# Ordering and placement of the mean and variance folds in the tensor engine's opening steps

A Trainium2 kernel in raw Bass, reviewed for correctness before it was run.

## The reference

~~~python
import numpy as np
import jax
import jax.numpy as jnp
def _softmax(x, axis=-1):
    return jax.nn.softmax(x, axis=axis)
def _gelu(x):
    return jax.nn.gelu(x, approximate=True)
def _silu(x):
    return jax.nn.silu(x)
def _sigmoid(x):
    return jax.nn.sigmoid(x)
def _layernorm(x, axis=-1, eps=1e-05):
    m = jnp.mean(x, axis=axis, keepdims=True)
    v = jnp.var(x, axis=axis, keepdims=True)
    return (x - m) / jnp.sqrt(v + eps)
def _scatter_add(tgt, idx, src, axis=0):
    return tgt.at[idx].add(src)
def _segment_sum(src, seg, n):
    return jax.ops.segment_sum(src, seg, n)
kernel_name = 'mk_conv_preact_d1_conv_nchw128_r4_14a504'
def setup_inputs(seed: int=0):
    np.random.seed(seed)
    _w = jnp.asarray
    def _rec_inputs():
        import jax
        import jax.numpy as jnp
        _gk = jax.random.key(seed)
        x = -0.0003957 + 1 * jax.random.normal(jax.random.fold_in(_gk, 1), (32, 32, 56, 56), jnp.float32)
        return x
    x = _rec_inputs()
    def _L0_conv_setup():
        import jax, jax.numpy as jnp
        import numpy as np
        DILATED_KS = (7, 7)
        SCALING = 1.0
        GROUPS = 1
        STRIDE = (1, 1)
        PADDING = (3, 3)
        def construct_kernel(weight, P):
            Hk, Wk = DILATED_KS
            lim_h, lim_w = (Hk // 2, Wk // 2)
            O, Cg, K = weight.shape
            ph = jnp.clip(P[0] * SCALING, -lim_h, lim_h) + lim_h
            pw = jnp.clip(P[1] * SCALING, -lim_w, lim_w) + lim_w
            ih = jnp.floor(ph).astype(jnp.int32)
            iw = jnp.floor(pw).astype(jnp.int32)
            rh = ph - ih
            rw = pw - iw
            cidx = jnp.broadcast_to(jnp.arange(Cg)[:, None], (Cg, K))
            kern = jnp.zeros((O, Cg, Hk, Wk), dtype=weight.dtype)
            corners = [(0, 0, (1 - rh) * (1 - rw)), (0, 1, (1 - rh) * rw), (1, 0, rh * (1 - rw)), (1, 1, rh * rw)]
            for di, dj, frac in corners:
                kern = kern.at[:, cidx, ih + di, iw + dj].add(weight * frac[None], mode='drop')
            return kern
        key = jax.random.key(seed)
        k1, k2, k3, k4 = jax.random.split(key, 4)
        x = jax.random.normal(k1, (32, 32, 56, 56), dtype=jnp.float32)
        weight = jax.random.normal(k2, (32, 32, 9), dtype=jnp.float32) * 0.05
        P = jax.random.normal(k3, (2, 32, 9), dtype=jnp.float32)
        bias = jax.random.normal(k4, (32,), dtype=jnp.float32) * 0.05
        return {'x': x, 'weight': weight, 'P': P, 'bias': bias}
    _L0_conv_all = _L0_conv_setup()
    _L0_conv_in = {k: v for k, v in _L0_conv_all.items() if k in ('weight', 'P', 'bias')}
    del _L0_conv_all
    return {'x': x, 'L0_conv_weight': _L0_conv_in['weight'], 'L0_conv_P': _L0_conv_in['P'], 'L0_conv_bias': _L0_conv_in['bias']}
def reference(x, L0_conv_weight, L0_conv_P, L0_conv_bias):
    import jax
    import jax.numpy as jnp
    def _L0_conv_ref(x, weight, P, bias):
        import jax, jax.numpy as jnp
        import numpy as np
        DILATED_KS = (7, 7)
        SCALING = 1.0
        GROUPS = 1
        STRIDE = (1, 1)
        PADDING = (3, 3)
        def construct_kernel(weight, P):
            Hk, Wk = DILATED_KS
            lim_h, lim_w = (Hk // 2, Wk // 2)
            O, Cg, K = weight.shape
            ph = jnp.clip(P[0] * SCALING, -lim_h, lim_h) + lim_h
            pw = jnp.clip(P[1] * SCALING, -lim_w, lim_w) + lim_w
            ih = jnp.floor(ph).astype(jnp.int32)
            iw = jnp.floor(pw).astype(jnp.int32)
            rh = ph - ih
            rw = pw - iw
            cidx = jnp.broadcast_to(jnp.arange(Cg)[:, None], (Cg, K))
            kern = jnp.zeros((O, Cg, Hk, Wk), dtype=weight.dtype)
            corners = [(0, 0, (1 - rh) * (1 - rw)), (0, 1, (1 - rh) * rw), (1, 0, rh * (1 - rw)), (1, 1, rh * rw)]
            for di, dj, frac in corners:
                kern = kern.at[:, cidx, ih + di, iw + dj].add(weight * frac[None], mode='drop')
            return kern
        kern = construct_kernel(weight, P)
        out = jax.lax.conv_general_dilated(x, kern, window_strides=STRIDE, padding=[(PADDING[0], PADDING[0]), (PADDING[1], PADDING[1])], dimension_numbers=('NCHW', 'OIHW', 'NCHW'), feature_group_count=GROUPS)
        return out + bias[None, :, None, None]
    def _gn(v, G=32, eps=1e-05):
        B_, C_, H_, W_ = v.shape
        g = v.reshape(B_, G, C_ // G, H_, W_)
        m = jnp.mean(g, axis=(2, 3, 4), keepdims=True)
        s = jnp.var(g, axis=(2, 3, 4), keepdims=True)
        return ((g - m) / jnp.sqrt(s + eps)).reshape(v.shape)
    def _ln_c(v, eps=1e-06):
        m = jnp.mean(v, axis=1, keepdims=True)
        s = jnp.var(v, axis=1, keepdims=True)
        return (v - m) / jnp.sqrt(s + eps)
    def _ln_t(v, eps=1e-05):
        m = jnp.mean(v, axis=-1, keepdims=True)
        s = jnp.var(v, axis=-1, keepdims=True)
        return (v - m) / jnp.sqrt(s + eps)
    def _to_tokens(v):
        B_, C_, H_, W_ = v.shape
        return v.reshape(B_, C_, H_ * W_).transpose(0, 2, 1)
    def _from_tokens(t, like):
        B_, C_, H_, W_ = like.shape
        return t.transpose(0, 2, 1).reshape(B_, C_, H_, W_)
    x = x + _L0_conv_ref(_gn(x), L0_conv_weight, L0_conv_P, L0_conv_bias)
    return x
_drawn_inputs = setup_inputs
def setup_inputs(seed=0):
    import zlib
    import numpy as np
    out = dict(_drawn_inputs(seed))
    spreads = {}
    factors = {}
    for name, (base, spread) in spreads.items():
        noise = np.random.default_rng([zlib.crc32(name.encode()), seed]).standard_normal(out[name].shape)
        drawn = base * np.exp(spread * noise) if base else spread * noise
        out[name] = jnp.asarray(drawn.astype(out[name].dtype))
    for name, factor in factors.items():
        out[name] = (out[name] * factor).astype(out[name].dtype)
    return out
~~~

## The kernel before

This version failed with a data race:

~~~text
PsumBankConflict: PSUM bank conflict (core 0): DVE READ(ps_stat) and the earlier PE WRITE(ps_stat) both use PSUM bank 7, partitions 0-31, and nothing orders them: the earlier instruction is PE instruction #282 and engine DVE is only synchronized with PE instructions through #281. Two engines may not access one 2048-byte PSUM bank within the same 32-partition quadrant at the same time, reads included and whether or not their bytes overlap (here partitions 0-63 on PE and 0-127 on DVE): the bank is one single-ported RAM per partition and the hardware does not arbitrate. On trn2 the NEFF runs to completion and NRT reports TRAINIUM_NC_ERROR_TYPE_PSUM_COLLISION (NRT_EXEC_COMPLETED_WITH_ERR, code 1004), a colliding read can return corrupted data and a colliding Activation or DVE write is mostly dropped; measured for every pairing of a PE write, an Activation read or write and a DVE read or write in one block, clean across quadrants and across banks. Order the two with a semaphore wait, or put them on different banks. (neuron-cc's scheduler fences such pairs, in a pass concourse does not run; Tile serializes the accesses to each PSUM bank.)
Prior Instruction I-2812 :  PE Matmult wait:S[negmean_ready]>=3 out=[dt.float32@ps_stat_set+2:[[512, 64], [1, 2]]] in=[dt.float32@moments_set+2:[[4, 128], [1, 2]], dt.float32@eye_set:[[128, 128], [1, 64]]] start_tensor_calc=True stop_tensor_calc=True tile_size=(128, 64) tile_position=(0, 0) 
[cut]
~~~

~~~python
import concourse.bass as bass
from concourse import mybir
from contextlib import ExitStack
BATCH, CH, SIDE = 32, 32, 56
TAPS = 7
POINTS = 9
GROUPS = 4
ROWS = SIDE // GROUPS
PER = 2
UNITS = BATCH // PER
PLANE = ROWS * SIDE
PAD = TAPS // 2
WPAD = 64
QW = SIDE // 4
QS = QW + 1
N = PER * ROWS * QW
SLOTS = ROWS + 1
XLINES = PER * SLOTS
HALF = 64
X_SCALE = 256.0
W_SCALE = 2048.0
EPS = 1e-5
RING = 4
WINDOW = (2, 1, 0, 3)
STREAMS = [(1, 1), (1, 0), (1, 2), (0, 1), (0, 0), (0, 2), (2, 1), (2, 0), (2, 2)]
NS = len(STREAMS)
BATCHES = [(0, 1), (1, 2), (3, 1), (4, 2), (6, 1), (7, 2)]
THIRDS = 3
DIFFS = 4
NORMS = 2
OUTS = 7
NEWTON = 5
DMA = 16
LOAD = PER * GROUPS * DMA
SHIFTS = GROUPS * DMA
CHUNKS = 3
CP = CH * CHUNKS
def build(nc, x, weight, P, bias, out):
    fp32 = mybir.dt.float32
    fp16 = mybir.dt.float16
    i32 = mybir.dt.int32
    ALU = mybir.AluOpType
    ACT = mybir.ActivationFunctionType
    AX = mybir.AxisListType
    ctx = ExitStack()
    with ctx:
        def sb(name, shape, dt):
            return ctx.enter_context(nc.sbuf_tensor(name, shape, dt))
        def ps(name, shape):
            return ctx.enter_context(nc.psum_tensor(name, shape, fp32))
        def sem(name):
            return ctx.enter_context(nc.semaphore(name))
        xraw = sb("xraw", [128, RING * PER, PLANE], fp32)
        junk = sb("junk", [128, 2, PER, PLANE], fp16)
        moments = sb("moments", [128, 2 * PER], fp32)
        ssq = moments[:, 0:PER]
        xsum = moments[:, PER:2 * PER]
        negmean = sb("negmean", [128, PER], fp32)
        var = sb("var", [128, PER], fp32)
        rinv = sb("rinv", [128, PER], fp32)
        rtmp = sb("rtmp", [128, PER], fp32)
        scale = sb("scale", [128, PER], fp32)
        offset = sb("offset", [128, PER], fp32)
        xn = sb("xn", [128, 2, 2, XLINES, WPAD // 2], fp32)
        d = sb("d", [128, 2, XLINES, WPAD // 2], fp32)
        e = sb("e", [128, 3, 2, XLINES, QS], fp32)
        xs = sb("xs", [128, 2, NS, 2, SLOTS, QS, PER], fp16)
        xb = sb("xb", [128, 2, NS, 2, SLOTS, QS, PER], fp16)
        m11 = sb("m11", [128, N], fp32)
        eo = sb("eo", [128, N, 2], fp32)
        part = sb("part", [128, 2, N, 2], fp32)
        result = sb("result", [128, 2, PER * PLANE], fp32)
        wnat = sb("wnat", [CH, CH * POINTS], fp32)
        pts = sb("pts", [CP, 2, CHUNKS], fp32)
        offs = sb("offs", [CP, 24], fp32)
        hat = sb("hat", [CP, CHUNKS, 24], fp32)
        ident = sb("ident", [CH, CH], fp32)
        eye = sb("eye", [128, 128], fp32)
        own = sb("own", [CP, CH], fp32)
        diag = sb("diag", [CP, CHUNKS, 16, CH], fp32)
        cols = sb("cols", [CP, CHUNKS, 8, CH], fp32)
        kern = sb("kern", [128, 4, 2, 2, HALF], fp32)
        sums4 = sb("sums4", [128, 5, 2, 2, HALF], fp32)
        w = sb("w", [128, 2, NS, 2, 2, HALF], fp16)
        wmax = sb("wmax", [CH, 1], fp32)
        srow = sb("srow", [1, 5], fp32)
        scales = sb("scales", [128, 3], fp32)
        biascol = sb("biascol", [128, 1], fp32)
        ones = sb("ones", [1, 128], fp32)
        unused = sb("unused", [1, 1], fp32)
        zeros = sb("zeros", [128, 512], fp16)
        ps_eo = ps("ps_eo", [128, 2, 512])
        ps_x = ps("ps_x", [128, 2, 512])
        ps_y = ps("ps_y", [128, 2, 512])
        ps_s = ps("ps_s", [128, 512])
        ps_stat = ps("ps_stat", [128, 512])
        var_ps = ps_stat[:, 0:PER]
        mean_ps = ps_stat[:, PER:2 * PER]
        first_image = sem("first_image")
        x_loaded = [sem(f"x_loaded_{r}") for r in range(RING)]
        stored = [sem("stored_even"), sem("stored_odd")]
        weights_loaded = sem("weights_loaded")
        points_loaded = sem("points_loaded")
        bias_loaded = sem("bias_loaded")
        shifted = [[sem(f"shifted_{'even' if par == 0 else 'odd'}_{b}") for b in range(THIRDS)] for par in range(2)]
        sum_ready = sem("sum_ready")
        negmean_ready = sem("negmean_ready")
        ssq_ready = sem("ssq_ready")
        folded = sem("folded")
        var_ready = sem("var_ready")
        rinv_ready = sem("rinv_ready")
        newton = sem("newton")
        normalised = sem("normalised")
        last_group_normalised = sem("last_group_normalised")
        differenced = sem("differenced")
        hi_ready = sem("hi_ready")
        lo_ready = sem("lo_ready")
        conv_done = sem("conv_done")
        m11_ready = sem("m11_ready")
        seeded = sem("seeded")
        combined = sem("combined")
        eye_built = sem("eye_built")
        own_built = sem("own_built")
        offs_built = sem("offs_built")
        ones_built = sem("ones_built")
        ident_built = sem("ident_built")
        zeros_built = sem("zeros_built")
        xn_zeroed = sem("xn_zeroed")
        ends_zeroed = sem("ends_zeroed")
        edges_zeroed = sem("edges_zeroed")
        hats = sem("hats")
        diag_ready = sem("diag_ready")
        cols_ready = sem("cols_ready")
        weights_turned = sem("weights_turned")
        wmax_ready = sem("wmax_ready")
        wmax_row = sem("wmax_row")
        srow_step = sem("srow_step")
        scales_in_psum = sem("scales_in_psum")
        scales_ready = sem("scales_ready")
        kern_in_psum = sem("kern_in_psum")
        kern_ready = sem("kern_ready")
        filt_summed = sem("filt_summed")
        whi_ready = sem("whi_ready")
        wlo_ready = sem("wlo_ready")
        marked = sem("marked")
        block = ctx.enter_context(nc.Block())
        def image(r, m):
            return xraw[:, r * PER + m, :]
        def dram_rows(t, u, m, g):
            return t[bass.ds(u * PER + m, 1), :, GROUPS - 1 - g::GROUPS, :].rearrange("m c n w -> (m c) n w")
        def fetch(queue, u, r, m, g):
            early = isinstance(u, int) and u == 0 and m == 0
            queue.dma_start(image(r, m)[32 * g:32 * g + 32, :].rearrange("c (n w) -> c n w", w=SIDE),
                            dram_rows(x, u, m, g)).then_inc(first_image if early else x_loaded[r], DMA)
        def loaded(r, nth):
            return LOAD * nth + (LOAD // PER if r == 0 else LOAD)
        def mean_fold(u):
            return 2 * u + 1
        def var_fold(u):
            return 2 * u + 2
        def put(queue, u, par, m, g):
            queue.dma_start(dram_rows(out, u, m, g),
                            result[32 * g:32 * g + 32, par, PLANE * m:PLANE * (m + 1)].rearrange(
                                "c (n w) -> c n w", w=SIDE)).then_inc(stored[par], DMA)
        def last_store(queue, first):
            for m in range(PER):
                queue.wait_ge(combined, OUTS * UNITS - 1 + m)
                for g in (first, first + 2):
                    put(queue, UNITS - 1, (UNITS - 1) % 2, m, g)
        def width(s):
            return QS - 1 if STREAMS[s] in ((1, 1), (1, 2), (2, 1), (2, 2)) else QS
        def stream(s, par, count):
            i, j = STREAMS[s]
            if j != 1:
                return e[:, i].rearrange("p s (m n) q -> p s m (n q)", m=PER)
            src = xn[:, par, 0] if i == 1 else d[:, i // 2]
            return src[:, :, 1:2 * width(s):2].rearrange("p (m n) q -> p m n q", m=PER)
        def halves(par, n, s, count):
            if count == 1:
                return xs[:, par, s, n, :, 0:width(s)].rearrange("p n q m -> p m n q")
            return xs[:, par, s:s + count, n].rearrange("p s n q m -> p s m (n q)")
        def both(ap, step):
            return bass.AP(tensor=ap.tensor, offset=ap.offset, ap=[ap.ap[0], [step, 2], *ap.ap[1:]])
        def bank(s):
            if s in (0, 3):
                return ps_s[:, 0:N]
            if s == 6:
                return ps_eo[:, 1, 0:N]
            return {1: ps_eo, 4: ps_x, 7: ps_y}[s - (s % 3 == 2)][:, (s % 3) - 1, 0:N]
        def pair_of(t):
            return t[:, :, 0:N].rearrange("p k n -> p n k")
        def two_phases(flat, k):
            return flat.rearrange("p (n k) -> p n k", k=4)[:, :, k::2]
        SUMS = [((1, 2), 0, 1), ((3, 4), 3, 3)]
        PURE = [(0, 4), (1, 7)]
        def filters(n):
            if n == 0:
                return sums4[:, 4:5], slice(0, 1)
            if n == 1:
                return sums4[:, 0:2], slice(1, 3)
            if n == 2:
                return sums4[:, 2:4], slice(3, 7, 3)
            if n == 3:
                return kern[:, 0::2], slice(4, 6)
            return kern[:, 1::2], slice(7, 9)
        FILTER_STEPS = 5
        FILTER_OF = (1, 2, 2, 3, 4, 4, 3, 5, 5)
        def flat(ap):
            return ap.rearrange("p s a b c -> p s (a b c)")
        @block.sync
        def _(sp):
            def load(u, r, groups=range(GROUPS)):
                for m in range(PER):
                    for g in groups:
                        fetch(sp, u, r, m, g)
            def store(u, par):
                sp.wait_ge(combined, OUTS * u + OUTS)
                for m in range(PER):
                    for g in range(GROUPS):
                        put(sp, u, par, m, g)
            load(0, 0, (0, 1))
            load(1, 1)
            sp.dma_start(biascol[:, :], bias.rearrange("(a c b) -> a c b", a=1, b=1)
                         .broadcast_to([GROUPS, CH, 1])).then_inc(bias_loaded, DMA)
            load(2, 2)
            load(3, 3)
            with sp.Fori(0, UNITS // RING - 1) as it:
                for h in range(RING):
                    u = it * RING + h
                    sp.wait_ge(seeded, 2 * u + 2)
                    sp.wait_ge(last_group_normalised, NORMS * u + NORMS)
                    load(u + RING, h)
                    store(u, h % 2)
            for u in range(UNITS - RING, UNITS - 1):
                store(u, u % 2)
            last_store(sp, 0)
            for par in range(2):
                sp.wait_ge(stored[par], LOAD * (UNITS // 2))
        @block.scalar
        def _(act):
            for m in range(PER):
                for g in (2, 3):
                    fetch(act, 0, 0, m, g)
            act.wait_ge(ones_built, 1)
            act.activation(unused[:, :], ones[:, 0:1], ACT.Abs_reciprocal_sqrt)
            def sums(u, r, nth):
                if isinstance(u, int) and u == 0:
                    act.wait_ge(first_image, LOAD // PER)
                else:
                    act.wait_ge(x_loaded[r], loaded(r, nth))
                    act.wait_ge(folded, mean_fold(u - 1))
                for m in range(PER):
                    if m and isinstance(u, int) and u == 0:
                        act.wait_ge(x_loaded[r], loaded(r, nth))
                    last = act.activation(junk[:, r % 2, m, :], image(r, m), ACT.Identity, accum_out=xsum[:, m:m + 1])
                last.then_inc(sum_ready, 1)
            def squares(u, r):
                act.wait_ge(negmean_ready, u + 1)
                if not isinstance(u, int) or u > 0:
                    act.wait_ge(folded, var_fold(u - 1))
                for m in range(PER):
                    last = act.activation(junk[:, r % 2, m, :], image(r, m), ACT.Square, bias=negmean[:, m:m + 1],
                                          accum_out=ssq[:, m:m + 1])
                last.then_inc(ssq_ready, 1)
            def root(u):
                act.wait_ge(var_ready, u + 1)
                act.activation(rinv[:, :], var[:, :], ACT.Abs_reciprocal_sqrt).then_inc(rinv_ready, 1)
            def normalise(u, r, first=False):
                act.wait_ge(newton, NEWTON * (u + 1))
                if not first:
                    act.wait_ge(differenced, DIFFS * (u - 1))
                    act.wait_ge(hi_ready, NS * (u - 1))
                    act.wait_ge(lo_ready, NS * (u - 1))
                for m in range(PER):
                    act.activation(xn[0:96, r % 2, :, SLOTS * m + 1:SLOTS * m + 1 + ROWS, 1:1 + SIDE // 2],
                                   image(r, m)[0:96, :].rearrange("p (n w k) -> p k n w", n=ROWS, k=2),
                                   ACT.Identity, bias=offset[0:96, m:m + 1],
                                   scale=scale[0:96, m:m + 1]).then_inc(normalised, 1)
            def high(u, par, s, count, first=False):
                if s == 0:
                    act.wait_ge(normalised, NORMS * (u + 1))
                    act.wait_ge(last_group_normalised, NORMS * (u + 1))
                else:
                    act.wait_ge(differenced, DIFFS * u + {1: 1, 3: 2, 4: 3, 6: 2, 7: 4}[s])
                if not first:
                    act.wait_ge(conv_done, NS * (u - 2) + s + count)
                act.activation(halves(par, 0, s, count), stream(s, par, count), ACT.Copy).then_inc(hi_ready, count)
            def middle(u, first=False):
                act.wait_ge(conv_done, NS * u + 1)
                if not first:
                    act.wait_ge(combined, OUTS * (u - 1) + 1)
                act.activation(m11[:, :], bank(0), ACT.Identity, bias=biascol[:, 0:1],
                               scale=scales[:, 1:2]).then_inc(m11_ready, 1)
            def seed(u, r, k, first=False):
                if first:
                    act.wait_ge(marked, 1)
                else:
                    act.wait_ge(combined, OUTS * (u - 1) + (4, 7)[k])
                photo = xraw[:, PER * r:PER * (r + 1), :].rearrange("p m (n k) -> p m n k", k=4)[:, :, :, k::2]
                act.activation(pair_of((ps_x, ps_y)[k]).rearrange("p (n m) k -> p m n k", m=PER), photo,
                               ACT.Copy, scale=scales[:, 2:3]).then_inc(seeded, 1)
            def step(u, h, nth, nxt, stats, early, first=False, second=False):
                a = 1 - h % 2
                if nxt:
                    high(u + 1, a, *BATCHES[0], first=first)
                    high(u + 1, a, *BATCHES[1], first=first)
                middle(u, first)
                seed(u, h, 0, first)
                if stats:
                    squares(u + 2, (h + 2) % RING)
                if nxt:
                    for batch in BATCHES[2:]:
                        high(u + 1, a, *batch, first=first)
                seed(u, h, 1, first)
                if stats:
                    root(u + 2)
                if early:
                    sums(u + 3, (h + 3) % RING, nth)
                if stats:
                    normalise(u + 2, (h + 2) % RING)
            sums(0, 0, 0)
            squares(0, 0)
            root(0)
            act.wait_ge(xn_zeroed, 6)
            normalise(0, 0, first=True)
            def take_filters(t):
                act.wait_ge(kern_in_psum, 2 * t + 2)
                act.wait_ge(scales_ready, 1)
                act.activation(kern[:, :, :, t, :].rearrange("p j q (r o) -> p r (j q) o", r=2),
                               (ps_eo, ps_x)[t][:, :, 0:256].rearrange("p r (v o) -> p r v o", o=CH),
                               ACT.Copy, scale=scales[:, 0:1]).then_inc(kern_ready, 1)
            def filter_high(n):
                act.wait_ge(filt_summed, (2, 1, 3, 0, 0)[n])
                act.wait_ge(kern_ready, 2)
                src, dst = filters(n)
                act.activation(flat(w[:, 0, dst]), flat(src), ACT.Copy).then_inc(whi_ready, 1)
            take_filters(0)
            take_filters(1)
            act.wait_ge(edges_zeroed, 2)
            high(0, 0, *BATCHES[0], first=True)
            high(0, 0, *BATCHES[1], first=True)
            filter_high(0)
            filter_high(1)
            sums(1, 1, 0)
            filter_high(2)
            high(0, 0, *BATCHES[2], first=True)
            high(0, 0, *BATCHES[3], first=True)
            squares(1, 1)
            act.wait_ge(bias_loaded, DMA)
            middle(0, first=True)
            high(0, 0, *BATCHES[4], first=True)
            filter_high(3)
            high(0, 0, *BATCHES[5], first=True)
            seed(0, 0, 0, first=True)
            root(1)
            filter_high(4)
            seed(0, 0, 1, first=True)
            sums(2, 2, 0)
            normalise(1, 1, first=True)
            high(1, 1, *BATCHES[0], first=True)
            high(1, 1, *BATCHES[1], first=True)
            squares(2, 2)
            sums(3, 3, 0)
            for batch in BATCHES[2:]:
                high(1, 1, *batch, first=True)
            root(2)
            normalise(2, 2)
            for h in range(1, RING):
                step(h, h, (h + 3) // RING, True, True, True)
            with act.Fori(1, UNITS // RING - 1) as it:
                for h in range(RING):
                    step(it * RING + h, h, it + (h + 3) // RING, True, True, True)
            for h in range(RING):
                u = UNITS - RING + h
                step(u, h, (u + 3) // RING, u + 1 < UNITS, u + 2 < UNITS, u + 3 < UNITS)
            last_store(act, 1)
        @block.vector
        def _(dve):
            def mean(u):
                dve.wait_ge(folded, mean_fold(u))
                dve.wait_ge(newton, NEWTON * u)
                dve.tensor_scalar(negmean[:, :], mean_ps, -1.0 / (SIDE * SIDE), None, ALU.mult
                                  ).then_inc(negmean_ready, 1)
            def spread(u):
                dve.wait_ge(folded, var_fold(u))
                dve.wait_ge(newton, NEWTON * u)
                dve.tensor_scalar(var[:, :], var_ps, 1.0 / (SIDE * SIDE), EPS, ALU.mult, ALU.add).then_inc(var_ready, 1)
            def less(o, x0, shift, x1):
                dve.tensor_tensor(o, both(x0, shift), both(x1, 0), ALU.subtract).then_inc(differenced, 1)
            def odd_differences(u, par):
                dve.wait_ge(normalised, NORMS * (u + 1))
                dve.wait_ge(last_group_normalised, NORMS * (u + 1))
                less(e[:, 1], xn[:, par, 0, :, 0:2 * QS:2], 2, xn[:, par, 0, :, 1:2 * QS:2])
            def differences(u, par):
                half = 2 * QS + 1
                dve.wait_ge(normalised, NORMS * (u + 1))
                dve.wait_ge(last_group_normalised, NORMS * (u + 1))
                if not isinstance(u, int) or u:
                    dve.wait_ge(lo_ready, NS * u)
                even = xn[:, par, 1, :, 0:half]
                before = bass.AP(tensor=even.tensor, offset=even.offset - 1, ap=even.ap)
                less(d[:, :, :, 0:half], before, 1, xn[:, par, 0, :, 0:half])
            def second_differences(u, i):
                dve.wait_ge(differenced, DIFFS * u + 2)
                less(e[:, i], d[:, i // 2, :, 0:2 * QS:2], 2, d[:, i // 2, :, 1:2 * QS:2])
            def low(u, par, s, count):
                dve.wait_ge(hi_ready, NS * u + s + count)
                dve.tensor_tensor(halves(par, 1, s, count), stream(s, par, count), halves(par, 0, s, count),
                                  ALU.subtract).then_inc(lo_ready, count)
            def add(o, psum, x):
                dve.scalar_tensor_tensor(o, psum, scales[:, 1:2], x, ALU.mult, ALU.add).then_inc(combined, 1)
            def twice(ap):
                return ap.unsqueeze(2).broadcast_to([128, N, 2])
            def outs_0(u):
                dve.wait_ge(conv_done, NS * u + 3)
                dve.wait_ge(m11_ready, u + 1)
                add(eo[:, :, :], pair_of(ps_eo), twice(m11[:, :]))
            def outs_1(u):
                dve.wait_ge(conv_done, NS * u + 4)
                dve.wait_ge(combined, OUTS * u + 1)
                add(part[:, 0], twice(bank(3)), eo[:, :, :])
            def outs_2(u, par, nth):
                dve.wait_ge(conv_done, NS * u + 6)
                dve.wait_ge(combined, OUTS * u + 2)
                dve.wait_ge(stored[par], LOAD * nth)
                for m in range(PER):
                    add(two_phases(result[:, par, PLANE * m:PLANE * (m + 1)], 0), pair_of(ps_x)[:, m::PER],
                        part[:, 0, m::PER])
            def outs_3(u):
                dve.wait_ge(conv_done, NS * u + 7)
                dve.wait_ge(combined, OUTS * u + 1)
                add(part[:, 1], twice(bank(6)), eo[:, :, :])
            def outs_4(u, par):
                dve.wait_ge(conv_done, NS * u + 9)
                dve.wait_ge(combined, OUTS * u + 5)
                for m in range(PER):
                    add(two_phases(result[:, par, PLANE * m:PLANE * (m + 1)], 1), pair_of(ps_y)[:, m::PER],
                        part[:, 1, m::PER])
            def step(u, h, nth, nxt, stats):
                a = 1 - h
                if nxt:
                    odd_differences(u + 1, a)
                    differences(u + 1, a)
                if not isinstance(u, int) or u:
                    outs_4(u - 1, a)
                if stats:
                    mean(u + 2)
                if nxt:
                    low(u + 1, a, *BATCHES[0])
                    low(u + 1, a, *BATCHES[1])
                    second_differences(u + 1, 0)
                    second_differences(u + 1, 2)
                outs_0(u)
                if nxt:
                    low(u + 1, a, *BATCHES[2])
                outs_1(u)
                if stats:
                    spread(u + 2)
                if nxt:
                    low(u + 1, a, *BATCHES[3])
                if nxt:
                    low(u + 1, a, *BATCHES[4])
                outs_2(u, h, nth)
                if nxt:
                    low(u + 1, a, *BATCHES[5])
                outs_3(u)
            dve.memset(zeros[:, :], 0.0).then_inc(zeros_built, 1)
            for n in range(16):
                g, r, t = n % 4, n // 4 % 2, n // 8
                dve.memset(offs[:, n:n + 1], -float(4 * t + WINDOW[g] - 1 + r)).then_inc(offs_built, 1)
            dve.memset(ones[:, :], 1.0).then_inc(ones_built, 1)
            dve.memset(xn[:, :, :, :, 0:1], 0.0).then_inc(xn_zeroed, 1)
            dve.memset(xn[:, :, :, :, 1 + SIDE // 2:WPAD // 2], 0.0).then_inc(xn_zeroed, 1)
            for par in range(2):
                dve.memset(xn[:, par, :, ::SLOTS, 1:1 + SIDE // 2], 0.0).then_inc(xn_zeroed, 1)
                dve.memset(xn[96:128, par, :, ROWS::SLOTS, 1:1 + SIDE // 2], 0.0).then_inc(xn_zeroed, 1)
            dve.wait_ge(points_loaded, 2 * DMA)
            dve.tensor_scalar(pts[:, :, :], pts[:, :, :], -float(PAD), float(PAD), ALU.max, ALU.min).then_inc(hats, 1)
            dve.wait_ge(hats, 1)
            dve.wait_ge(offs_built, 16 + 8)
            for a, b, t in ((0, 16, 0), (16, 24, 1)):
                dve.scalar_tensor_tensor(hat[:, :, a:b], pts[:, t, :].unsqueeze(2).broadcast_to([CP, CHUNKS, b - a]),
                                         float(PAD), offs[:, a:b].unsqueeze(1).broadcast_to([CP, CHUNKS, b - a]),
                                         ALU.add, ALU.add).then_inc(hats, 1)
            dve.wait_ge(hats, 3)
            dve.scalar_tensor_tensor(hat[:, :, :], hat[:, :, :], -1.0, hat[:, :, :], ALU.mult, ALU.min
                                     ).then_inc(hats, 1)
            dve.wait_ge(hats, 4)
            dve.tensor_scalar(hat[:, :, :], hat[:, :, :], 1.0, 0.0, ALU.add, ALU.max).then_inc(hats, 1)
            dve.wait_ge(weights_loaded, DMA)
            dve.tensor_reduce(wmax[:, :], wnat[:, :], AX.X, ALU.max, apply_absolute_value=True
                              ).then_inc(wmax_ready, 1)
            dve.wait_ge(hats, 5)
            dve.wait_ge(own_built, 1 + CHUNKS)
            dve.wait_ge(weights_turned, 1)
            for k in range(CHUNKS):
                if k == 1:
                    mean(0)
                dve.tensor_tensor(diag[:, k], hat[:, k, 0:16].unsqueeze(2).broadcast_to([CP, 16, CH]),
                                  own[:, :].unsqueeze(1).broadcast_to([CP, 16, CH]), ALU.mult
                                  ).then_inc(diag_ready, 1)
                dve.tensor_tensor(cols[:, k], ps_s[0:CP, CH * k:CH * k + CH].unsqueeze(1).broadcast_to([CP, 8, CH]),
                                  hat[:, k, 16:24].unsqueeze(2).broadcast_to([CP, 8, CH]), ALU.mult
                                  ).then_inc(cols_ready, 1)
            spread(0)
            dve.wait_ge(wmax_row, 1)
            dve.tensor_reduce(srow[:, 0:1], ps_y[0:1, 0, 0:CH], AX.X, ALU.max).then_inc(srow_step, 1)
            dve.wait_ge(srow_step, 1)
            dve.tensor_scalar(srow[:, 1:2], srow[:, 0:1], 2.0 ** -60, None, ALU.max).then_inc(srow_step, 1)
            dve.wait_ge(srow_step, 2)
            dve.tensor_scalar(srow[:, 0:1].bitcast(i32), srow[:, 1:2].bitcast(i32), 0x7F800000, None,
                              ALU.bitwise_and).then_inc(srow_step, 1)
            dve.wait_ge(srow_step, 3)
            dve.reciprocal(srow[:, 1:2], srow[:, 0:1]).then_inc(srow_step, 1)
            dve.wait_ge(srow_step, 4)
            dve.tensor_scalar(srow[:, 2:3], srow[:, 1:2], W_SCALE, None, ALU.mult).then_inc(srow_step, 1)
            dve.tensor_scalar(srow[:, 3:4], srow[:, 0:1], 1.0 / (W_SCALE * X_SCALE), None,
                              ALU.mult).then_inc(srow_step, 1)
            dve.tensor_scalar(srow[:, 4:5], srow[:, 1:2], W_SCALE * X_SCALE, None, ALU.mult).then_inc(srow_step, 1)
            dve.wait_ge(scales_in_psum, 1)
            dve.tensor_copy(scales[:, :], ps_s[:, 128:131]).then_inc(scales_ready, 1)
            dve.wait_ge(scales_ready, 1)
            def filter_sum(n, o, a, b):
                dve.tensor_tensor(flat(o), flat(a), flat(b), ALU.add).then_inc(filt_summed, 1)
            def filter_low(n):
                dve.wait_ge(whi_ready, n + 1)
                src, dst = filters(n)
                dve.tensor_tensor(flat(w[:, 1, dst]), flat(src), flat(w[:, 0, dst]), ALU.subtract
                                  ).then_inc(wlo_ready, 1)
            odd_differences(0, 0)
            dve.wait_ge(kern_ready, 2)
            filter_sum(0, sums4[:, 0:2], kern[:, 0::2], kern[:, 1::2])
            dve.wait_ge(filt_summed, 1)
            filter_sum(2, sums4[:, 4:5], sums4[:, 0:1], sums4[:, 1:2])
            filter_sum(1, sums4[:, 2:4], kern[:, 0:2], kern[:, 2:4])
            low(0, 0, *BATCHES[0])
            low(0, 0, *BATCHES[1])
            filter_low(0)
            differences(0, 0)
            mean(1)
            second_differences(0, 0)
            low(0, 0, *BATCHES[2])
            filter_low(1)
            low(0, 0, *BATCHES[3])
            filter_low(2)
            second_differences(0, 2)
            low(0, 0, *BATCHES[4])
            spread(1)
            low(0, 0, *BATCHES[5])
            filter_low(3)
            outs_0(0)
            outs_1(0)
            filter_low(4)
            outs_2(0, 0, 0)
            mean(2)
            odd_differences(1, 1)
            low(1, 1, *BATCHES[0])
            low(1, 1, *BATCHES[1])
            differences(1, 1)
            second_differences(1, 0)
            low(1, 1, *BATCHES[2])
            low(1, 1, *BATCHES[3])
            outs_3(0)
            second_differences(1, 2)
            spread(2)
            low(1, 1, *BATCHES[4])
            low(1, 1, *BATCHES[5])
            step(1, 1, 0, True, True)
            with dve.Fori(1, UNITS // 2 - 2) as it:
                for h in range(2):
                    step(it * 2 + h, h, it, True, True)
            for h in range(4):
                u = UNITS - 4 + h
                step(u, u % 2, u // 2, u + 1 < UNITS, u + 2 < UNITS)
            outs_4(UNITS - 1, 1)
        @block.gpsimd
        def _(pool):
            for t in range(2):
                pool.dma_start(pts[:, t, :], P[t:t + 1].rearrange("t c (a k) -> (t c a) k", a=CHUNKS)
                               ).then_inc(points_loaded, DMA)
            pool.dma_start(wnat[:, :], weight.rearrange("o c k -> o (c k)")).then_inc(weights_loaded, DMA)
            pool.memset(ident[:, :], 0.0).then_inc(ident_built, 1)
            pool.wait_ge(ident_built, 1)
            pool.affine_select(out=ident[:, :], in_=ident[:, :], compare_op=ALU.not_equal, fill=1.0,
                               base=0, pattern=[[-1, CH]], channel_multiplier=1).then_inc(ident_built, 1)
            for n in range(8):
                j, q = n // 2, n % 2
                pool.memset(offs[:, 16 + n:17 + n], -float(4 * q + j)).then_inc(offs_built, 1)
            pool.memset(own[:, :], 0.0).then_inc(own_built, 1)
            for n in range(CHUNKS):
                pool.wait_ge(own_built, n + 1)
                pool.affine_select(out=own[:, :], in_=own[:, :], compare_op=ALU.not_equal, fill=1.0,
                                   base=-n, pattern=[[-CHUNKS, CH]], channel_multiplier=1).then_inc(own_built, 1)
            pool.memset(eye[:, :], 0.0).then_inc(eye_built, 1)
            for n, k in enumerate(range(1 - GROUPS, GROUPS)):
                cut = eye[:, 32 * max(k, 0):128 + 32 * min(k, 0)]
                pool.wait_ge(eye_built, n + 1)
                pool.affine_select(out=cut, in_=cut, compare_op=ALU.not_equal, fill=1.0, base=32 * min(k, 0),
                                   pattern=[[-1, 128 - 32 * abs(k)]], channel_multiplier=1).then_inc(eye_built, 1)
            for par in range(2):
                pool.memset(xs[:, par, 0::6, :, :, QS - 1, :].rearrange("p s a n m -> p s (a n) m"), 0.0
                            ).then_inc(edges_zeroed, 1)
            for b in range(THIRDS):
                pool.memset(xb[:, :, 3 * b + 2, 1, SLOTS - 1], 0.0).then_inc(ends_zeroed, 1)
            def shift(u, par, b):
                pool.wait_ge(hi_ready, NS * u + 3 * b + 3)
                pool.wait_ge(lo_ready, NS * u + 3 * b + 3)
                line = QS * PER
                run = 3 * 2 * SLOTS * line
                src = xs[:, par, 3 * b:3 * b + 3].rearrange("p s a n q m -> p (s a n q m)")
                dst = xb[:, par, 3 * b:3 * b + 3].rearrange("p s a n q m -> p (s a n q m)")
                for g in (0, 2, 1, 3):
                    past, k = divmod(WINDOW[g] + 2, GROUPS)
                    f = WINDOW.index(k)
                    pool.dma_start(dst[32 * g:32 * g + 32, 0:run - line * past],
                                   src[32 * f:32 * f + 32, line * past:run]).then_inc(shifted[par][b], DMA)
            def newton_step(u):
                k = NEWTON * u
                pool.wait_ge(rinv_ready, u + 1)
                pool.tensor_tensor(rtmp[:, :], rinv[:, :], rinv[:, :], ALU.mult).then_inc(newton, 1)
                pool.wait_ge(newton, k + 1)
                pool.tensor_tensor(rtmp[:, :], rtmp[:, :], var[:, :], ALU.mult).then_inc(newton, 1)
                pool.wait_ge(newton, k + 2)
                pool.tensor_scalar(rtmp[:, :], rtmp[:, :], -0.5 * X_SCALE, 1.5 * X_SCALE,
                                   ALU.mult, ALU.add).then_inc(newton, 1)
                pool.wait_ge(newton, k + 3)
                if u:
                    pool.wait_ge(normalised, NORMS * u)
                    pool.wait_ge(last_group_normalised, NORMS * u)
                pool.tensor_tensor(scale[:, :], rtmp[:, :], rinv[:, :], ALU.mult).then_inc(newton, 1)
                pool.wait_ge(newton, k + 4)
                pool.wait_ge(negmean_ready, u + 1)
                pool.tensor_tensor(offset[:, :], scale[:, :], negmean[:, :], ALU.mult).then_inc(newton, 1)
            def normalise(u):
                newton_step(u)
                pool.wait_ge(newton, NEWTON * (u + 1))
                if u > 1:
                    pool.wait_ge(differenced, DIFFS * (u - 1))
                    pool.wait_ge(hi_ready, NS * (u - 1))
                    pool.wait_ge(lo_ready, NS * (u - 1))
                for m in range(PER):
                    pool.tensor_scalar(xn[96:128, u % 2, :, SLOTS * m:SLOTS * m + ROWS, 1:1 + SIDE // 2],
                                       image(u % RING, m)[96:128, :].rearrange("p (n w k) -> p k n w", n=ROWS, k=2),
                                       scale[96:128, m:m + 1], offset[96:128, m:m + 1], ALU.mult, ALU.add
                                       ).then_inc(last_group_normalised, 1)
            pool.wait_ge(ends_zeroed, THIRDS)
            pool.wait_ge(xn_zeroed, 6)
            normalise(0)
            for u in range(UNITS):
                shift(u, u % 2, 0)
                if u == 0:
                    shift(u, u % 2, 1)
                    shift(u, u % 2, 2)
                if u + 1 < UNITS:
                    normalise(u + 1)
                if u:
                    shift(u, u % 2, 1)
                    shift(u, u % 2, 2)
        @block.tensor
        def _(pe):
            pe.wait_ge(zeros_built, 1)
            for n in range(8):
                pe.matmul(ps_y[:, n % 2, 0:N], zeros[:, 0:128], zeros[:, 0:N], start=True, stop=True)
            pe.wait_ge(weights_loaded, DMA)
            pe.wait_ge(ident_built, 2)
            by_point = wnat[:, :].rearrange("o (p k) -> o k p", k=CHUNKS)
            for k in range(CHUNKS):
                last = pe.matmul(ps_s[0:CP, CH * k:CH * k + CH], by_point[:, k], ident[:, :], start=True, stop=True)
            last.then_inc(weights_turned, 1)
            pe.wait_ge(wmax_ready, 1)
            pe.matmul(ps_y[0:1, 0, 0:CH], wmax[:, :], ident[:, :], start=True, stop=True).then_inc(wmax_row, 1)
            def fold_columns(a, b):
                for p in (0, HALF):
                    last = pe.matmul(ps_stat[p:p + HALF, a:b], eye[:, p:p + HALF], moments[:, a:b],
                                     start=True, stop=True)
                last.then_inc(folded, 1)
            def mean(u):
                pe.wait_ge(sum_ready, u + 1)
                pe.wait_ge(negmean_ready, u)
                fold_columns(PER, 2 * PER)
            def variance(u):
                pe.wait_ge(ssq_ready, u + 1)
                pe.wait_ge(var_ready, u)
                fold_columns(0, PER)
            pe.wait_ge(ones_built, 1)
            for k in range(CHUNKS):
                pe.wait_ge(diag_ready, k + 1)
                pe.wait_ge(cols_ready, k + 1)
                if k == 0:
                    pe.wait_ge(eye_built, 2 * GROUPS)
                    mean(0)
                if k == 1:
                    variance(0)
                if k == 2:
                    pe.wait_ge(srow_step, 7)
                    pe.matmul(ps_s[:, 128:131], ones[:, :], srow[:, 2:5], start=True, stop=True
                              ).then_inc(scales_in_psum, 1)
                for n in range(4):
                    last = pe.matmul((ps_eo, ps_x)[n // 2][:, n % 2, 0:256],
                                     diag[:, k, 4 * n:4 * n + 4, :].rearrange("p g c -> p (g c)"),
                                     cols[:, k].rearrange("p v o -> p (v o)"), start=k == 0, stop=k == CHUNKS - 1)
                    if k == CHUNKS - 1:
                        last.then_inc(kern_in_psum, 1)
            def mark(n):
                return pe.matmul((ps_x, ps_y)[n // 2 % 2][:, n % 2, 0:N], zeros[:, 0:128], zeros[:, 0:N],
                                 start=True, stop=True)
            pe.wait_ge(kern_ready, 2)
            pe.wait_ge(scales_ready, 1)
            pe.wait_ge(hi_ready, 3)
            for n in range(8):
                mark(n)
            mean(1)
            for n in range(8):
                last = mark(n)
            last.then_inc(marked, 1)
            def convolve(u, par, s, nth):
                i, j = STREAMS[s]
                pe.wait_ge(whi_ready, FILTER_OF[s])
                pe.wait_ge(lo_ready, NS * u + s + 1)
                into = bank(s).rearrange("p (n q) -> p n q", n=ROWS)
                order = [(n, q, t) for n in range(3) for q in range(2 if s < NS - 1 else 1) for t in range(2)]
                fresh = s not in (4, 5, 7, 8)
                for c, (n, q, t) in enumerate(order):
                    if n == 2 and order[c - 1][0] == 1:
                        pe.wait_ge(wlo_ready, FILTER_OF[s])
                    wide = min(QW, width(s) - q)
                    for p, xs_or_xb in ((HALF, xs), (0, xb)):
                        if c == 0 and p == 0 and s % 3 == 0:
                            pe.wait_ge(shifted[par][s // 3], SHIFTS * (nth + 1))
                        moving = xs_or_xb[:, par, s, n % 2, t:t + ROWS, q:q + wide, :]
                        last = pe.matmul(into[p:p + HALF, :, 0:PER * wide], w[:, n // 2, s, q, t, :],
                                         moving.rearrange("p n q m -> p n (q m)"),
                                         start=fresh and c == 0, stop=c == len(order) - 1,
                                         skip_group_check=not fresh)
                last.then_inc(conv_done, 1)
            def step(u, par, nth, stats, first=False, second=False):
                for s in range(NS):
                    if s == 0 and not first:
                        pe.wait_ge(combined, OUTS * (u - 1) + 2)
                    if s == 2 and not first:
                        pe.wait_ge(combined, OUTS * (u - 1) + 5)
                    if s == 3:
                        pe.wait_ge(m11_ready, u + 1)
                    if first:
                        if s == 2:
                            variance(1)
                        if s == 6:
                            mean(2)
                    elif stats:
                        if s == 1:
                            if second:
                                variance(2)
                            mean(u + 2)
                        if s == 5:
                            variance(u + 2)
                    if s == 4:
                        pe.wait_ge(seeded, 2 * u + 1)
                    if s == 6:
                        pe.wait_ge(combined, OUTS * u + 1)
                    if s == 7:
                        pe.wait_ge(seeded, 2 * u + 2)
                    convolve(u, par, s, nth)
            for u in range(2):
                step(u, u, 0, True, first=u == 0, second=u == 1)
            with pe.Fori(1, UNITS // 2 - 2) as it:
                for h in range(2):
                    step(it * 2 + h, h, it, True)
            for h in range(4):
                u = UNITS - 4 + h
                step(u, u % 2, u // 2, u + 2 < UNITS)
def kernel(**inputs):
    import numpy as np
    import concourse.bacc as bacc
    from concourse.bass_utils import run_bass_kernel_spmd
    nc = bacc.Bacc("TRN2", target_bir_lowering=False, num_devices=1)
    arrays, args = {}, []
    for name in ("x", "L0_conv_weight", "L0_conv_P", "L0_conv_bias"):
        a = np.ascontiguousarray(inputs[name])
        arrays[name] = a
        args.append(nc.dram_tensor(name, a.shape, mybir.dt.from_np(a.dtype), kind="ExternalInput").ap())
    args.append(nc.dram_tensor("out", (BATCH, CH, SIDE, SIDE), mybir.dt.float32, kind="ExternalOutput").ap())
    build(nc, *args)
    r = run_bass_kernel_spmd(nc, [arrays], core_ids=[0])
    return r.results[0]["out"]
~~~

## The change

The group-norm statistics of units two ahead are folded across partitions by small matmuls into one PSUM bank, `ps_stat`, between the convolution streams. The change makes each mean fold wait on `var_ready` until the vector engine has read the previous unit's variance out of that bank. It also gives step 1 its own schedule: `variance(2)`, `mean(3)` and `variance(3)` go before streams 1, 3 and 7, so the tensor engine has convolution work between the folds. The steady loop keeps its mean before stream 1 and its variance before stream 5.

~~~diff
--- before.py
+++ after.py
@@ -676,8 +676,10 @@
                 last.then_inc(folded, 1)
             def mean(u):
                 pe.wait_ge(sum_ready, u + 1)
                 pe.wait_ge(negmean_ready, u)
+                if not isinstance(u, int) or u:
+                    pe.wait_ge(var_ready, u)
                 fold_columns(PER, 2 * PER)
             def variance(u):
                 pe.wait_ge(ssq_ready, u + 1)
                 pe.wait_ge(var_ready, u)
@@ -745,12 +747,17 @@
                         if s == 2:
                             variance(1)
                         if s == 6:
                             mean(2)
+                    elif second:
+                        if s == 1:
+                            variance(2)
+                        if s == 3:
+                            mean(3)
+                        if s == 7:
+                            variance(3)
                     elif stats:
                         if s == 1:
-                            if second:
-                                variance(2)
                             mean(u + 2)
                         if s == 5:
                             variance(u + 2)
                     if s == 4:
~~~

## The check

The check is the build for the chip, then a run in the instruction-level simulator with its race detector on. The run must end, and the outputs must be finite and agree with the reference within bounds. The ways it can end:

A. it passes
B. a data race: two accesses to the same memory (SBUF, PSUM or DRAM) that nothing orders, a PSUM bank conflict among them
C. a semaphore race: a wait that different increments can meet, or an increment or clear that is not ordered with a wait and can change what the wait sees
D. deadlock or hang: instructions wait on each other for ever, whether the build finds the cycle, the simulator stops, or the run times out
E. NaN or inf turns up in an output or on the way
F. wrong values: finite, but they differ from the reference by more than the check allows
G. a read of memory that was never written or still holds another tile's data, or an access out of bounds
H. the build refuses the kernel: no space, an operand or instruction that the hardware rules do not allow, or a check of the builder such as low-precision accumulation
I. the chip stops the program with an error

## The review, before the run

**PSUM bank 7 (`ps_stat`).** The tensor engine writes it in `fold_columns`; the vector engine reads it in `mean` and `spread`. Per the Trainium skill's PSUM page, two engines collide on a bank and quadrant even at disjoint columns, so every neighbouring pair must be ordered.
- The fold order is mean(0), var(0), mean(1), var(1), mean(2), var(2), mean(3), var(3), mean(4) and so on. `folded` therefore reaches 2u+1 and 2u+2 exactly as `mean_fold` and `var_fold` expect.
- DVE `mean(u)` before PE `variance(u)`: `ssq_ready >= u+1` needs `squares(u)`, which waits on `negmean_ready >= u+1`. This is ordered through ACT. The same chain already held for units 0 to 2 in the failing run.
- DVE `spread(u)` before PE `mean(u+1)`: this is now direct through `pe.wait_ge(var_ready, u)`. Only unit 3 lacked it, because `sums(3, 3, 0)` precedes `root(2)` on ACT. Elsewhere `sums(u+1)` follows `root(u)`, so the new wait is already met.

**Deadlock in step 1, the place deserving least trust.**
- PE stream 0 needs `combined >= 2`, `lo_ready >= 10` and `shifted[1][0] >= 64`. All come before `spread(2)` on DVE and before `normalise(2)` on Pool.
- `variance(2)` runs before stream 1 and releases `spread(2)`, then `root(2)`, the Newton step and both normalise halves of unit 2.
- At s=3, `m11_ready >= 2` needs `middle(1)`. Before it, ACT does `root(2)`, `normalise(2, 2)` and two `high(2, ...)` batches. The second needs `differenced >= 9` from `odd_differences(2, 0)`, which precedes DVE `mean(3)`. None of them needs `folded >= 7`.
- `mean(3)` needs `sum_ready >= 4`, `negmean_ready >= 3` and `var_ready >= 3`, all available by then.
- DVE `mean(3)` then needs `folded >= 7` and `newton >= 15`. Both arrive.
- Before s=7, PE needs `seeded >= 3`, which requires only `combined >= 4`. It also needs `combined >= 8` from `outs_0(1)`, which precedes `spread(3)` on DVE.
- `variance(3)` at s=7 needs `squares(3)`, which follows `seed(1, 1, 0)` and needs `negmean_ready >= 4`. It precedes the `seeded >= 4` wait in code order, and nothing in it depends on `seed(1, 1, 1)`.
- `spread(3)` follows `outs_1(1)`, which needs `conv_done >= 13`. PE reaches s=7 without anything that follows `spread(3)`.

**Steady loop.** `mean(u+2)` before stream 1 needs `sums(u+2)`, which comes in ACT step u-1 after `root(u+1)`. `variance(u+2)` before stream 5 needs `squares(u+2)`, which follows `seed(u, 0)`. No wait points forward. PE and DVE loop over units 2–11 and finish 12–15; ACT loops over 4–11; the sync loop covers 0–11.

**Other shared state.**
- `moments`: `sums` and `squares` wait for the previous fold through `folded`. Safe.
- `negmean`, `var`, `rinv`: rewrites wait on `newton >= 5u`, which implies the earlier ACT reads. Safe.
- `ps_s`, `ps_eo`: guarded by `m11_ready` and `combined` at +1, +2 and +5. Safe.
- `ps_x`, `ps_y`: seeds wait on `combined` +4 and +7, and PE waits on `seeded`. The marks leave the written bits set, and no later `start` touches these banks. Safe.
- `xs`, `xb`: `high` waits on `conv_done` two units back, and PE waited on `shifted` first. Safe.
- `xn`: both normalisers wait on `differenced`, `hi_ready` and `lo_ready`. Safe.
- `xraw`, `result`: guarded by `seeded`, `last_group_normalised` and `stored[par]`. Safe.
- `var_ready` is incremented only by DVE, so the new wait has one source.

**Build and numerics.** The loop expression in the new wait is the same form as the neighbouring waits. Operands and arithmetic are unchanged. The fp16 high/low products and their scale are untouched. The residual doubt is that the convolutions of units 2 and later were not reached by the failing run.

Chances: A 0.87, B 0.04, C 0.01, D 0.03, E 0.01, F 0.02, G 0.01, H 0.005, I 0.005.

Forecast: A

## The result

The version passed the check. It also gave the right result on a Trainium2 chip.

## Why

**The earlier failure.** The tool message names a PE write to `ps_stat` columns 2 and 3 with the wait `S[negmean_ready]>=3`. That is `mean(3)`, whose `pe.wait_ge(negmean_ready, u)` has u = 3. DVE was ordered only after PE #281, the instruction just before it.

In the old step 1, `variance(2)` and `mean(3)` stood back to back before stream 1. #281 is therefore the last matmul of `variance(2)`, and the DVE reader is almost certainly `spread(2)`, which waits for `folded` >= 6. The DVE instruction itself lies in the cut part of the message. The column ranges differ, but the bank is the same.

**Why only unit 3.** `mean(u)` waits for `sum_ready`. For units 1 and 2, and from unit 4 on, ACT runs `sums(u)` after `root(u - 1)`, and `root` waits for the `var_ready` of `spread(u - 1)`. In the opening, `sums(3, 3, 0)` comes before `root(2)`, so that chain is missing.

**What orders it now.** `pe.wait_ge(var_ready, u)` makes PE wait for `spread(2)` directly.

The new placement would by itself give the same order. At s = 3, `pe.wait_ge(m11_ready, u + 1)` comes first in PE's code. It needs `middle(1)`, which follows `root(2)` on ACT. By code reading, either edit alone orders this pair; neither was run alone.

The other direction, DVE `mean(u)` before PE `variance(u)`, holds through ACT: `squares(u)` waits `negmean_ready, u + 1`, and `variance(u)` waits `ssq_ready, u + 1`.

**Why the places in step 1 do not deadlock.**
- `variance(2)` stands at s = 1, before PE's s = 3 wait for `m11_ready` >= 2. On ACT, `root(2)` stands before `middle(1)`. Had `variance(2)` been put at s = 3, behind that wait, PE would wait for `middle(1)` while ACT waited in `root(2)` for a variance not yet folded (not run).
- Pool places `normalise(2)` after `shift(1, 1, 0)` and before `shift(1, 1, 1)`. Streams 0 to 2 need only the first shift, so PE reaches `variance(2)`. Stream 3 needs the second, by which time `root(2)` can run.
- `mean(3)` stands at s = 3. On DVE, `mean(3)` precedes `outs_0(1)`, and PE's s = 6 wait needs `combined` >= 8 from `outs_0(1)`. Moved to s = 7, behind that wait, `mean(3)` would hang both engines (not run).
- `variance(3)` stands at s = 7, and in PE's code it precedes the wait for `seeded` >= 4. On ACT, `squares(3)` precedes `seed(1, 1, 1)`. With the fold after that wait there would still be no cycle, since `seed(1, 1, 1)` does not need it; of unit 1's output steps, `spread(3)` on DVE follows only `outs_0(1)` and `outs_1(1)`, which need `conv_done` up to 13.

**Counts.** The fold order is still mean, variance, unit by unit, so `folded` reaches 2u + 1 and 2u + 2 as the readers expect. The new `elif second:` branch does for unit 3 what `elif stats:` would have done, plus `variance(2)`; nothing is folded twice or skipped. The first fold of step 2 is then `mean(4)`, before stream 1.

**Numbers.** No operand changed. Each fold has `start=True, stop=True`, so no sum is carried between folds in the shared bank.

**Not settled.** The pass covers both edits together. It does not show which was needed, nor whether the wider spacing saves time.

## On a chip

This version also gave the right result on a Trainium2 chip, so the result is not left open for that run. A simulator pass alone would not show how a real bank collision behaves: the Trainium skill's PSUM page says the hardware does not arbitrate and a colliding read can be wrong near the edge of the overlap even without an error. Timing on the chip is shown by nothing here.

## The review in hindsight

The forecast was right. The deciding step was to find why only one unit was unordered: "Only unit 3 lacked it, because `sums(3, 3, 0)` precedes `root(2)` on ACT." That tied the tool message to one pair and showed that the new wait closes it while being already met elsewhere.

The second deciding step was walking step 1 in code order on PE, ACT, DVE and Pool, with the semaphore values, to show that the three folds of step 1, of which `mean(3)` and `variance(3)` moved, wait on nothing behind them.

One thing was left unsaid. The review credits the order to `pe.wait_ge(var_ready, u)` alone, but the s = 3 wait for `m11_ready` already implies `spread(2)` through `root(2)` and `middle(1)`. This does not alter the conclusion.

## What to carry to other kernels

When two small results share one PSUM bank, order every write after the previous read of the bank and every read after the previous write, even if the columns differ; the tool message counts the conflict "whether or not their bytes overlap". An order that comes only through another engine's program order can hold in the steady loop and be missing in the prologue, where the calls are arranged differently, so check the opening trips separately. When a fold or a wait is moved between steps, list the waits ahead of it in that engine's code and check that none of them depends on what the fold releases.
